# A change to a kernel

A Trainium2 kernel in raw Bass. Each change is traced through the code before it is run; then its result is given, and at the end why.

## The inputs

From the reference program:

~~~python
kernel_name = 'mk_vit_tower_d2_tok_img512_r4_c2bea9'
~~~

The reference program's inputs, by name, type and shape:

~~~text
x: float32 [32, 3, 96, 96]
L0_tok_W_main: float32 [64, 768]
L0_tok_b_main: float32 [64]
L0_tok_W_sx: float32 [16, 768]
L0_tok_b_sx: float32 [16]
L0_tok_W_sy: float32 [16, 768]
L0_tok_b_sy: float32 [16]
L0_tok_ln_g: float32 [128]
L0_tok_ln_b: float32 [128]
L0_attn_Wq: float32 [128, 128]
L0_attn_Wk: float32 [128, 128]
L0_attn_Wv: float32 [128, 128]
L0_attn_Wo: float32 [128, 128]
L0_attn_W1: float32 [512, 128]
L0_attn_b1: float32 [512]
L0_attn_W2: float32 [128, 512]
L0_attn_b2: float32 [128]
L0_attn_g1: float32 [128]
L0_attn_be1: float32 [128]
L0_attn_g2: float32 [128]
L0_attn_be2: float32 [128]
L0_ffn_W1: float32 [128, 128]
L0_ffn_b1: float32 [128]
L0_ffn_W2: float32 [128, 128]
L0_ffn_b2: float32 [128]
L1_attn_K1_w: float32 [128, 128]
L1_attn_K1_b: float32 [128]
L1_attn_Q1_w: float32 [128, 128]
L1_attn_K2_w: float32 [128, 128]
L1_attn_K2_b: float32 [128]
L1_attn_Q2_w: float32 [128, 128]
L1_attn_V_w: float32 [128, 128]
L1_attn_lambda_q1: float32 [8, 1]
L1_attn_lambda_k1: float32 [8, 1]
L1_attn_lambda_q2: float32 [8, 1]
L1_attn_lambda_k2: float32 [8, 1]
L1_attn_gn_w: float32 [128]
L1_attn_gn_b: float32 [128]
L1_attn_out_w: float32 [128, 128]
L1_attn_out_b: float32 [128]
L1_ffn_ln1_g: float32 [128]
L1_ffn_ln1_b: float32 [128]
L1_ffn_wq: float32 [128, 128]
L1_ffn_wk: float32 [128, 128]
L1_ffn_wv: float32 [128, 128]
L1_ffn_wo: float32 [128, 128]
L1_ffn_ln2_g: float32 [128]
L1_ffn_ln2_b: float32 [128]
L1_ffn_wr: float32 [128, 64]
L1_ffn_w1: float32 [64, 128, 512]
L1_ffn_b1: float32 [64, 512]
L1_ffn_w2: float32 [64, 512, 128]
L1_ffn_b2: float32 [64, 128]
~~~

## The kernel

This version passes the check below. Parts that the changes do not touch are left out, as marked.

~~~python
from contextlib import ExitStack
import numpy as np
import concourse.bass as bass
from concourse import mybir
ALU = mybir.AluOpType
ACT = mybir.ActivationFunctionType
F32 = mybir.dt.float32
BF16 = mybir.dt.bfloat16
U32 = mybir.dt.uint32
AX_X = mybir.AxisListType.X
D = 128
H = 8
HD = D // H
QUADS = 4
IMG = 32
CH, PX, GRID = 3, 16, 6
SEQ = GRID * GRID
T = IMG * SEQ
NB = 4
IB = IMG // NB
TB = T // NB
TP = 96
TPB = TB // TP
NT = T // TP
PAIRS = IB // 2
HALF = 64
SROWS = HALF + SEQ
F0 = 512
FC = F0 // D
E, FF = 64, 512
CAP = 2 * (T * 2 // E)
SLOTS = E * CAP
ST = SLOTS // D
XW = D + 2
RING = 11
CHUNKS = (2, 6, 8, 8, 8, 8, 8, 8, 8)
NX = 4
NY = 8
LAG = 2
PART = 64
HEAD_WARM = 12
PACE = 3
WORK = 17088
WARM = 10
EPS = 1e-5
NOWHERE = 1.0e6
GSIZE = D // 4 * SEQ
CONST = {}
_at = 0
for _name, _n in (("ident", D), ("swap", D), ("order", D), ("group", D), ("parity", 2), ("cos", SEQ), ("sin", SEQ),
                  ("iota_e", E), ("before", TP), ("ones", TP), ("ids", 2 * NT)):
    CONST[_name] = (_at, _n)
    _at += _n
CONST_COLS = _at
BLOCKS = {}
_at = 0
for _name, _n in (("tok", 6), ("L0_attn_Wq", 1), ("L0_attn_Wq_rot", 1), ("L0_attn_Wk", 1), ("L0_attn_Wk_rot", 1),
                  ("L0_attn_Wv", 1), ("L0_attn_Wo", 1), ("L0_attn_W1", FC), ("L0_attn_W2", FC),
                  ("L0_ffn_W1", 1), ("L0_ffn_W2", 1), ("L1_attn_Q1_w", 1), ("L1_attn_K1_w", 1), ("L1_attn_Q2_w", 1),
                  ("L1_attn_K2_w", 1), ("L1_attn_V_w", 1), ("L1_attn_out_w", 1), ("L1_ffn_wq", 1), ("L1_ffn_wk", 1),
                  ("L1_ffn_wv", 1), ("L1_ffn_wo", 1)):
    BLOCKS[_name] = (_at, _n)
    _at += _n
NBLOCKS = _at
ROWS = ["L0_tok_ln_g", "L0_tok_ln_b", "L0_attn_g1", "L0_attn_be1", "L0_attn_b2", "L0_attn_g2", "L0_attn_be2",
        "L0_ffn_b2", "L1_attn_out_b", "L1_ffn_ln2_g", "L1_ffn_ln2_b"]
COLS = ["L0_attn_g1", "L0_attn_be1", "L0_ffn_b1", "L1_attn_K1_b", "L1_attn_K2_b", "L1_attn_gn_w", "L1_attn_gn_b",
        "L1_ffn_ln1_g", "L1_ffn_ln1_b", "L1_ffn_ln2_g", "L1_ffn_ln2_b"]
NCOLS = len(COLS) + FC + 1
LAMBDAS = ["L1_attn_lambda_q1", "L1_attn_lambda_k1", "L1_attn_lambda_q2", "L1_attn_lambda_k2"]
def constants():
    c = np.zeros((D, CONST_COLS), np.float32)
    def put(name, value):
        a, n = CONST[name]
        value = np.asarray(value, np.float32)
        c[:value.shape[0], a:a + n] = value
    put("ident", np.eye(D))
    f = np.arange(D)
    q, r = f // 32, f % 32
    partner = np.where(r < 16, f ^ 32, -1)
    swap = np.zeros((D, D))
    swap[partner[r < 16], f[r < 16]] = 1
    put("swap", swap)
    order = np.zeros((D, D))
    order[f, np.where(r < 16, 64 + 16 * q + r, 16 * q + r - 16)] = 1
    put("order", order)
    put("group", (f[:, None] // 32 == f[None, :] // 32))
    put("parity", np.stack([(f // HD) % 2 == 0, (f // HD) % 2 == 1], 1))
    half = HD // 2
    inv = (np.float32(1.0) / np.float32(10000.0) ** (np.arange(0, HD, 2, dtype=np.float32) / np.float32(HD)))
    angle = (np.arange(SEQ, dtype=np.float32)[:, None] * inv.astype(np.float32)[None, :]).astype(np.float32)
    d = f % HD
    put("cos", np.cos(angle)[:, d % half].T)
    put("sin", (np.sin(angle)[:, d % half] * np.where(d < half, -1.0, 1.0)).T)
    put("iota_e", np.tile(np.arange(E), (D, 1)))
    t = np.arange(TP)
    put("before", t[:, None] < t[None, :])
    put("ones", np.ones((D, TP)))
    ids = np.zeros((TP, NT, 2))
    n = np.arange(NT)[None, :]
    for k in range(2):
        ids[:, :, k] = 2 * ((n // TPB * TP + t[:, None]) * TPB + n % TPB) + k
    put("ids", ids.reshape(TP, -1))
    return c
def packed(ins):
    put = {"const": constants()}
    x = ins["x"].reshape(NB, IB, CH, GRID, PX, GRID, PX).transpose(2, 4, 6, 0, 1, 3, 5)
    put["patches"] = x.reshape(6, D, NB, TB).transpose(1, 2, 0, 3)
    hp = PX // 2
    w = np.zeros((QUADS, 2, PX, CH, PX, PX), ins["x"].dtype)
# ... lines 111 to 124 left out
    put["weights"] = np.concatenate([blocks[name].reshape(-1, D, D) for name in BLOCKS]).transpose(1, 0, 2)
    bias = np.stack([np.stack([ins["L0_tok_b_sx" if q < 2 else "L0_tok_b_sy"], ins["L0_tok_b_main"][PX * q:PX * q + PX]])
                     for q in range(QUADS)]).reshape(1, D)
    put["cols"] = np.concatenate([ins[name].reshape(1, D) for name in COLS] + [ins["L0_attn_b1"].reshape(FC, D), bias]).T
# ... lines 129 to 136 left out
ORDERS_FOUND = {
# ... lines 138 to 250 left out
def plan(engine):
    return [tuple((w.split(":")[0], int(w.split(":")[1]))) for w in ORDERS_FOUND[engine].split()]
ENGINES = ("pe", "act", "dve", "pool")
SOFT = ("rope_scores", "dif_scores", "dif_scores2", "moe_scores")
JOBS = {"tok_z": 1, "tok_shift": 1, "tok_turn": 1,
# ... lines 256 to 260 left out
def build(nc, ins, out):
    ORDER = {engine: plan(engine) for engine in ENGINES}
# ... lines 263 to 275 left out
    def counts(engine, steps):
        found, total = {}, 0
        for stage, b in ORDER[engine]:
            if stage in steps:
                total += steps[stage]
                found[stage, b] = total
        return found
    def by_part(engine, names):
        return {(s.split("_")[0], b): n for (s, b), n in counts(engine, dict.fromkeys(names, 1)).items()}
# ... lines 285 to 299 left out
    with ctx:
        def sb(name, shape, dt=F32):
            return ctx.enter_context(nc.sbuf_tensor(name, shape, dt))
        def sem(name):
            return ctx.enter_context(nc.semaphore(name))
        SC = PAIRS * 2 * SEQ
        scores = ctx.enter_context(nc.psum_tensor("scores", [D, QUADS, 512], F32))
        banks = [ctx.enter_context(nc.psum_tensor(f"bank{i}", [D, 512], F32)) for i in range(4)]
        bank_full = [sem(f"bank{i}_full") for i in range(4)]
        ring = sb("ring", [D, RING, 1024])
        cst = sb("cst", [D, CONST_COLS])
        def const(name, rows=D):
            a, n = CONST[name]
            return cst[0:rows, a:a + n]
        work = sb("work", [D, WORK])
        class Share:
            def __init__(self):
                self.at = 0
            def take(self, shape, dt=F32):
                n = int(np.prod(shape))
                a = work[:, self.at:self.at + n]
                self.at += n
                assert self.at <= WORK, self.at
                names = "abcdef"[:len(shape)]
                return a.rearrange(f"p ({' '.join(names)}) -> p {' '.join(names)}", **dict(zip(names, shape)))
# ... lines 325 to 341 left out
        xrows = third.take([E, XW])
        xe = third.take([NX, CAP])
        hT = third.take([NX, FC, CAP])
        ys = third.take([NY, D])
        gmT = third.take([NB, TB])[0:E]
        yT = third.take([NX, CAP])
# ... lines 348 to 393 left out
        xslot = nc.dram_tensor("slot_rows", [SLOTS, XW], F32, kind="Internal").ap()
        ytok = nc.dram_tensor("expert_rows", [2 * T, D], F32, kind="Internal").ap()
# ... lines 396 to 403 left out
        S = {n: sem(n) for n in names}
# ... lines 405 to 411 left out
        def bank(job):
            n = job_number[job]
            return banks[n % 4]
        def fill(pe, job):
            n = job_number[job]
            if n >= 4:
                name, count = taken(jobs[n - 4])
                pe.wait_ge(S[name], count)
            return banks[n % 4]
        def filled(job):
            return bank_full[job_number[job] % 4]
        def read(eng, job):
            n = job_number[job]
            eng.wait_ge(bank_full[n % 4], n // 4 + 1)
            return banks[n % 4]
# ... lines 427 to 449 left out
            def __init__(self, eng, s):
                self.eng, self.s, self.n = eng, s, 0
            def step(self, ins):
                ins.then_inc(self.s, 1)
                self.n += 1
            def link(self, ins):
                self.step(ins)
                self.eng.wait_ge(self.s, self.n)
            def settle(self):
                self.eng.wait_ge(self.s, self.n)
        def block_of(name, i=0):
            return wT[:, BLOCKS[name][0] + i, :]
        def row(name):
            return rows[:, ROWS.index(name), :].unsqueeze(1).broadcast_to([TP, TPB, D])
        def col(name):
            i = COLS.index(name)
            return cols[:, i:i + 1]
        def tiles(t, b):
            return t[:, TPB * b:TPB * b + TPB, :]
        def x_of(stage, b):
            return xT[:, 1 if stage.startswith("mix") else 0, b % 2, :]
        def grid(ap):
            return ap.rearrange("p (i r c) -> p i r c", r=GRID, c=GRID)
        def back_of(b):
            return ring[0:TP, b, 0:TPB * 2 * D].rearrange("p (n c) -> p n c", n=TPB)
        block = ctx.enter_context(nc.Block())
        @block.sync
        def _(sp):
# ... lines 478 to 480 left out
            sp.dma_start(cols[:, :], ins["cols"]).then_inc(S["cols_in"], 16)
            sp.dma_start(cst[:, :], ins["const"]).then_inc(S["const_in"], 16)
            for b in range(1, NB):
                sp.dma_start(patchT[:, b, :, :], ins["patches"][:, b, :, :]).then_inc(x_in[b], 16)
# ... lines 485 to 502 left out
            for c in range(len(CHUNKS)):
                at = slice(chunk_at[c], chunk_at[c + 1])
                sp.dma_start(xrows[0:CAP, at, :], xslot.rearrange("(s e) c -> s e c", e=E)[:, at, :]).then_inc(rows_here[c], 16)
            for e in range(RING, E):
                s = e % RING
                sp.wait_ge(S["y_full"], e - RING + 1)
                sp.dma_start(ring[:, s, :], ins["experts"][e]).then_inc(w_here[s], 16)
            sp.wait_ge(S["ys_ready"], E)
            for i in range(NY):
                sp.wait_ge(ys_gone[i], 16 * (E // NY))
            for b in range(NB):
                sp.dma_start(back_of(b).rearrange("p n c -> p (n c)"), ytok.rearrange("(b p m) c -> b p (m c)", b=NB, p=TP)[b]
                             ).then_inc(back_in[b], 16)
            for b in range(NB):
                sp.wait_ge(S["final_ready"], b + 1)
                sp.dma_start(out.rearrange("i s c -> (i s) c").rearrange("(n p) c -> p n c", p=TP)[:, TPB * b:TPB * b + TPB, :],
                             tiles(res, b)).then_inc(S["stored"], 16)
            sp.wait_ge(S["stored"], 16 * NB)
        @block.gpsimd
        def _(pool):
# ... lines 523 to 530 left out
            pool.wait_ge(S["const_in"], 16)
            pool.tensor_copy(before16[:, :], const("before", TP)).then_inc(S["before_made"], 1)
            def rsqrt(stage, b, twice=False):
                pool.wait_ge(S["var"], var_of[stage, b])
# ... lines 535 to 542 left out
                if not twice:
                    pool.tensor_tensor(n, n, r, ALU.mult).then_inc(S["rstd_ready"], 1)
                    return
                st.step(pool.tensor_tensor(n, n, r, ALU.mult))
# ... lines 547 to 550 left out
            for stage, b in ORDER["pool"]:
# ... lines 552 to 567 left out
                if stage == "tok_norm_a" and b == NB - 1:
                    pool.wait_ge(S["z_biased"], NB)
                    pool.memset(probs[:, :, :, :, :, SEQ:HALF], 0.0).then_inc(S["probs_pads"], 1)
                if stage == "src_norm_a" and b == NB - 1:
                    pool.wait_ge(x_in[NB - 1], 16)
                    st.link(pool.memset(mid[:, :, :], 0.0))
                    for k in range(2):
                        pool.dma_start(ytok.rearrange("(k p n) c -> k p (n c)", k=2, p=TP)[k], mid[:, :, :].rearrange("p n c -> p (n c)")
                                       ).then_inc(S["zero_in"], 16)
                if stage == "tok_norm_b":
                    pool.wait_ge(S["normed"], normed_count["tok", b])
                    if b == 0:
                        pool.wait_ge(S["rows_in"], 16)
                    st.link(pool.tensor_tensor(tiles(h, b), tiles(h, b), row("L0_tok_ln_g"), ALU.mult))
                    pool.tensor_tensor(tiles(h, b), tiles(h, b), row("L0_tok_ln_b"), ALU.add).then_inc(S["h_norm"], 1)
                if stage == "x2_norm_b":
                    pool.wait_ge(S["normed"], normed_count["x2", b])
                    st.link(pool.tensor_tensor(tiles(norm, b), tiles(norm, b), row("L0_attn_g2"), ALU.mult))
                    pool.tensor_tensor(tiles(norm, b), tiles(norm, b), row("L0_attn_be2"), ALU.add).then_inc(S["x2_ready"], 1)
                if stage == "rt_gate" and b < NB - 1:
                    pool.wait_ge(S["picked"], b + 1)
                    pool.wait_ge(S["run_ready"], b + 1)
# ... lines 590 to 596 left out
                if stage == "rt_count":
                    t = slice(TPB * b, TPB * b + TPB)
                    if b >= 2:
                        pool.wait_ge(slots_sent[b - 2], 16 * 2 * TPB)
                    st.link(pool.tensor_copy(xrow[:, b % 2, :, :, D], const("ids", TP).rearrange("p (n k) -> p n k", k=2)[:, t, :]))
                    pool.wait_ge(S["rows_doubled"], b + 1)
                    if b == 0:
# ... lines 604 to 606 left out
                    for n in range(TPB):
                        for k in range(2):
                            pool.indirect_dma_start(out=xslot[:, :], out_offset=bass.IndirectOffsetOnAxis(ap=flat_u[:, TPB * b + n, k:k + 1], axis=0),
                                                    in_=xrow[:, b % 2, n, k, :], in_offset=None, bounds_check=SLOTS - 1, oob_is_err=False
                                                    ).then_inc(slots_sent[b] if b < NB - 1 else last_sent[2 * n + k], 16)
                if stage == "rope_qk":
                    pool.wait_ge(S["rot_parts"], 4 * b + 2)
# ... lines 614 to 616 left out
                if stage == "gn_rstd":
                    pool.wait_ge(S["gn_back"], b + 1)
                    im = slice(IB * b, IB * b + IB)
                    st.link(pool.tensor_scalar(gn_s[:, 3, im], gn_s[:, 3, im], EPS, None, ALU.add))
                    st.link(pool.tensor_tensor(gn_s[:, 3, im], gn_s[:, 3, im], minus_half[:, 0:1].broadcast_to([D, IB]), ALU.pow))
                    pool.tensor_scalar(gn_s[:, 3, im], gn_s[:, 3, im], col("L1_attn_gn_w"), 0.0, ALU.mult, ALU.add
                                       ).then_inc(S["gn_ready"], 1)
                if stage == "x1_affine":
# ... lines 625 to 628 left out
                    pool.wait_ge(S["normed"], normed_count["x1", b])
                    st.link(pool.tensor_tensor(tiles(mid, b), tiles(norm, b), row("L0_attn_g1"), ALU.mult))
                    pool.tensor_tensor(tiles(mid, b), tiles(mid, b), row("L0_attn_be1"), ALU.add).then_inc(S["affine_ready"], 1)
            for e in range(E):
                pool.wait_ge(S["put_ready"], chunk_of[e] + 1)
                pool.wait_ge(S["ys_ready"], e + 1)
                pool.indirect_dma_start(out=ytok[:, :], out_offset=bass.IndirectOffsetOnAxis(ap=put_u[:, e:e + 1], axis=0),
                                        in_=ys[0:CAP, e % NY, :], in_offset=None, bounds_check=2 * T - 1, oob_is_err=False
                                        ).then_inc(ys_gone[e % NY], 16)
        @block.tensor
        def _(pe):
            def mm(o, a, b, start=True, stop=True):
                return nc.tensor.matmul(o, a, b, start=start, stop=stop)
            def turn(stage, b):
                job = (stage, b, 0)
                o = fill(pe, job)
                pe.wait_ge(S["normed"], normed_count[stage.split("_")[0], b])
                for i in range(TPB):
                    source = {"src_turn": src[:, TPB * b + i, :], "rt_turn": xrow[:, b % 2, i, 0, 0:D]}.get(stage, norm[:, TPB * b + i, :])
                    last = nc.tensor.transpose(o[:, TP * i:TP * i + TP], source, const("ident")[0:TP, 0:TP])
                last.then_inc(filled(job), 1)
            def features(job, w, b, n=None):
                o = fill(pe, job)
                x = x_of(job[0], b) if job[0] in ("net_in", "mix_in") else xTp[:, b % 2, 0:IB, 0:SEQ]
                mm(o[:, 0:TB], w, x).then_inc(filled(job), 1)
            def tokens(job, lhs, rhs_list, width=D, open_=False):
                o = banks[job_number[job] % 4] if open_ else fill(pe, job)
                for i in range(TPB):
                    for k, rhs in enumerate(rhs_list):
                        last = mm(o[0:TP, width * i:width * i + width], lhs(k, i), rhs, start=(k == 0 and not open_),
                                  stop=(k == len(rhs_list) - 1 and (i == TPB - 1 or not open_)))
                last.then_inc(filled(job), 1)
            def biased(job, name):
                o = fill(pe, job)
                pe.wait_ge(S["rows_in"], 16)
                mm(o[0:TP, 0:TPB * D], const("ones")[0:1, :], rows[0:1, ROWS.index(name), :].unsqueeze(1).broadcast_to([1, TPB, D]),
                   start=True, stop=False)
            def values(stage, b, w):
                part = {"rope_v": "src", "dif_v": "dif", "moe_v": "moe"}[stage]
                pe.wait_ge(S["x_turned"], turned_count[part, b])
                for half in range(2):
                    job = (stage, b, half)
                    o = fill(pe, job)
                    for i in range(IB // 2):
                        at = IB // 2 * half + i
                        last = mm(o[:, D * i:D * i + D], xTp[:, b % 2, at:at + 2, :].rearrange("p i s -> p (i s)"), w)
                    last.then_inc(filled(job), 1)
            def score(stage, b, s):
                n = soft_n[stage, b]
                if n >= 1:
                    pe.wait_ge(S["exp_in"], n)
                else:
                    pe.wait_ge(S["scores_zero"], 1)
                for p in range(PAIRS):
                    for a in range(2):
                        t = SEQ * (2 * p + a)
                        for q in range(QUADS):
                            last = mm(scores[HALF * a:HALF * a + SEQ, q, 2 * SEQ * p:2 * SEQ * (p + 1)],
                                      qT[32 * q:32 * q + 32, b % 2, s, t:t + SEQ], kM[32 * q:32 * q + 32, b % 2, s, :, t:t + SEQ])
                last.then_inc(S["s_full"], 1)
            def flip(stage, b):
                name = stage.split("_")[0]
                n = flip_n[name + str(b)]
                if name == "dif":
                    pe.wait_ge(S["mixed"], b + 1)
                else:
                    pe.wait_ge(S["probs_ready"], probs_count[name + "_sums", b])
                if n == 0:
                    pe.wait_ge(S["probs_pads"], 1)
                for p in range(PAIRS):
                    job = (stage, b, p)
                    o = fill(pe, job)
                    for q in range(QUADS):
                        last = nc.tensor.transpose(o[:, SROWS * q:SROWS * (q + 1)],
                                                   probs[0:SROWS, n % 2, q, p, :, :].rearrange("p a k -> p (a k)"),
                                                   const("ident")[0:SROWS, 0:SROWS])
                    last.then_inc(filled(job), 1)
            def weigh(stage, b):
# ... lines 707 to 720 left out
            for _ in range(WARM):
                mm(banks[3][:, 0:D], idle[:, :], idle[:, :])
            for stage, b in ORDER["pe"]:
                def ctx_tile(k, i):
                    return ctxT[:, TB * b + TP * i:TB * b + TP * i + TP]
                if stage == "tok_z":
                    if b == 0:
                        pe.wait_ge(S["patch_weights_in"], 16)
                        pe.wait_ge(S["first_patches_in"], 16)
                    else:
                        pe.wait_ge(x_in[b], 16)
                    job = (stage, b, 0)
# ... lines 733 to 738 left out
                elif stage == "tok_shift":
# ... lines 740 to 743 left out
                    o = fill(pe, job)
                    mm(o[:, 0:TB], const("swap"), zraw[:, TB * b:TB * b + TB]).then_inc(filled(job), 1)
                elif stage == "tok_turn":
                    pe.wait_ge(S["tok_added"], b + 1)
                    tokens((stage, b, 0), lambda k, i: tokT[:, TB * b + TP * i:TB * b + TP * i + TP], [const("order")])
                elif stage in ("src_turn", "x1_turn", "mix_turn", "dif_turn", "moe_turn", "rt_turn"):
                    turn(stage, b)
# ... lines 751 to 769 left out
                elif stage in ("rope_out", "moe_out"):
                    pe.wait_ge(S["ctx_ready"], ctx_count[stage.replace("out", "pv"), b])
                    tokens((stage, b, 0), ctx_tile, [block_of("L0_attn_Wo") if stage == "rope_out" else block_of("L1_ffn_wo")])
                elif stage == "net_in":
                    pe.wait_ge(S["x_turned"], turned_count["x1", b])
# ... lines 775 to 800 left out
                elif stage == "gn_sum":
                    job = (stage, b, 0)
                    o = fill(pe, job)
                    pe.wait_ge(S["gn_stat"], gn_n[stage, b])
                    mm(o[:, 0:IB], const("group"), gn_s[:, 0, IB * b:IB * b + IB]).then_inc(filled(job), 1)
                elif stage == "gn_var":
                    job = (stage, b, 0)
                    o = fill(pe, job)
                    pe.wait_ge(S["gn_stat"], gn_n[stage, b])
                    mm(o[:, 0:IB], const("group"), gn_s[:, 2, IB * b:IB * b + IB]).then_inc(filled(job), 1)
                elif stage == "dif_out":
                    biased((stage, b, 0), "L1_attn_out_b")
# ... lines 813 to 815 left out
                    pe.wait_ge(S["x_turned"], turned_count["moe", b])
                    for j in range(2):
                        features((stage, b, j), block_of(("L1_ffn_wq", "L1_ffn_wk")[j]), b)
                elif stage == "moe_v":
                    values(stage, b, block_of("L1_ffn_wv"))
                elif stage == "moe_scores":
                    pe.wait_ge(S["q_ready"], q_count["moe_qk", b])
                    pe.wait_ge(S["k_ready"], k_count["moe_qk", b])
                    score(stage, b, 0)
                elif stage == "rt_logits":
                    if b == 0:
                        pe.wait_ge(S["late_in"], 48)
                        pe.wait_ge(S["before_made"], 1)
                    pe.wait_ge(S["x_turned"], turned_count["rt", b])
                    tokens((stage, b, 0), lambda k, i: x_of(stage, b)[:, TP * i:TP * i + TP], [wr[:, :]], width=E)
                elif stage == "rt_count":
                    pe.wait_ge(S["picked"], b + 1)
                    pe.wait_ge(S["run_ready"], b + 1)
                    job = (stage, b, 0)
                    o = fill(pe, job)
                    for i in range(TPB):
                        to = o[0:TP, E * i:E * i + E]
                        mm(to, before16[:, :], oh_both[:, TPB * b + i, :], start=True, stop=False)
                        for j in range(i):
                            mm(to, ones16[:, :], oh_both[:, TPB * b + j, :], start=False, stop=False)
                        last = mm(to, ones16[:, :], run[:, b, :], start=False, stop=True)
                    last.then_inc(filled(job), 1)
            def bias_turn(b):
                pe.wait_ge(S["gm_ready"], b + 1)
                if b >= 1:
                    pe.wait_ge(S["gmT_ready"], b)
                for i in range(TPB):
                    last = nc.tensor.transpose(scores[0:E, 3, TP * i:TP * i + TP], gm[:, TPB * b + i, :], const("ident")[0:TP, 0:TP])
                last.then_inc(S["gm_turned"], 1)
            def bias(b, o):
                pe.wait_ge(S["gmT_ready"], b + 1)
                for i in range(TPB):
                    last = mm(o[0:TP, D * i:D * i + D], gmT[:, b, TP * i:TP * i + TP], b2nat[:, :])
                last.then_inc(S["bias_full"], 1)
            def x_turn(e):
                pe.wait_ge(rows_here[chunk_of[e]], 16)
                if e >= 2:
                    pe.wait_ge(S["xe_ready"], e - 1)
                nc.tensor.transpose(banks[2 + e % 2][:, 0:CAP], xrows[0:CAP, e, 0:D], const("ident")[0:CAP, 0:CAP]
                                    ).then_inc(bank_full[2 + e % 2], 1)
            def stay_awake(n):
                for _ in range(n):
                    mm(scores[:, 0, 0:D], wT[:, 0, :], wT[:, 1, :])
            pe.wait_ge(S["exp_in"], len(soft_n))
            for b in range(4):
                jobs_left = [n for n in range(len(jobs)) if n % 4 == b]
                name, count = taken(jobs[jobs_left[-1]])
                pe.wait_ge(S[name], count)
            bias_turn(0)
            bias_turn(1)
            bias(0, banks[0])
            bias_turn(2)
            bias(1, banks[1])
            bias_turn(3)
            bias(2, scores[:, 2, :])
            bias(3, scores[:, 3, :])
            for n in range(2 * TPB):
                pe.wait_ge(last_sent[n], 16)
                stay_awake(PACE)
            stay_awake(HEAD_WARM)
            def y_turn(g):
                pe.wait_ge(S["yT_ready"], g + 1)
                if g >= 2:
                    pe.wait_ge(S["ys_ready"], g - 1)
                nc.tensor.transpose(banks[g % 2][0:CAP, D:2 * D], yT[:, g % NX, :], const("ident")).then_inc(S["y_turned"], 1)
            x_turn(0)
            x_turn(1)
            for e in range(E + LAG + 1):
                if e + 2 < E:
                    x_turn(e + 2)
                f = e - LAG
                if f >= 1:
                    y_turn(f - 1)
                if e < E:
                    pe.wait_ge(S["xe_ready"], e + 1)
                    pe.wait_ge(w_here[e % RING], 16 * (e // RING + 1))
                    if e == 2:
                        pe.wait_ge(S["bias_added"], 3)
                    if e >= 3:
                        pe.wait_ge(S["h_full"], e - 2)
                    for c in range(FC):
                        for u in range(0, D, PART):
                            last = mm(scores[u:u + PART, e % 3, CAP * c:CAP * c + CAP], ring[:, e % RING, D * c + u:D * c + u + PART],
                                      xe[:, e % NX, :])
                    last.then_inc(S["h_in"], 1)
                if 0 <= f < E:
                    pe.wait_ge(S["h_full"], f + 1)
                    pe.wait_ge(S["bias_added"], min(f + 1, 2))
                    if f >= 2:
                        pe.wait_ge(S["yT_ready"], f - 1)
                    for c in range(FC):
                        for u in range(0, D, PART):
                            last = mm(banks[f % 2][u:u + PART, 0:CAP], ring[:, f % RING, FF + D * c + u:FF + D * c + u + PART],
                                      hT[:, f % NX, c, :], start=(c == 0), stop=(c == FC - 1))
                    last.then_inc(S["y_full"], 1)
        @block.scalar
        def _(act):
            def go(o, i, f=ACT.Copy, **kw):
                return nc.scalar.activation(o, i, f, **kw)
            act.wait_ge(S["idle_made"], 1)
            go(sm[0:1, 0, 0:1], idle[0:1, 0:1], ACT.Exp)
            for stage, b in ORDER["act"]:
                name = stage.split("_")[0]
                tok = slice(TB * b, TB * b + TB)
                if stage == "rope_v" and b == NB - 1:
                    act.wait_ge(S["lam_ready"], 1)
                    go(lambdas[:, 0:2, :], lambdas[:, 0:2, :], ACT.Exp).then_inc(S["lam_ready"], 1)
                if stage == "tok_z":
                    if b == 0:
                        act.wait_ge(S["cols_in"], 16)
                    job = (stage, b, 0)
                    o = read(act, job)
                    go(zraw[:, tok], o[:, 0:TB]).then_inc(S["z_raw"], 1)
                    go(tokT[:, tok], o[:, 0:TB], ACT.Identity, bias=tok_bias[:, 0:1]).then_inc(S["z_biased"], 1)
                elif stage == "tok_turn":
                    o = read(act, (stage, b, 0))
                    go(tiles(h, b), o[0:TP, 0:TPB * D].rearrange("p (n c) -> p n c", c=D)).then_inc(S["tok_back"], 1)
                elif stage.endswith("_norm_b"):
# ... lines 939 to 943 left out
                    for g in range(TPB * b, TPB * b + TPB):
                        to = xrow[:, b % 2, g - TPB * b, 0, 0:D] if name == "rt" else dst[:, g, :]
                        last = go(to, source[:, g, :], ACT.Identity, scale=rstd[:, g, 0:1], bias=rstd[:, g, 2:3])
                    if name == "moe":
# ... lines 948 to 952 left out
                elif stage in ("src_turn", "mix_turn", "dif_turn"):
                    job = (stage, b, 0)
                    o = read(act, job)
                    dst, again, u = x_of(stage, b), None, o[:, 0:TB]
                    if stage != "mix_turn":
                        dst, again, u = xTp[:, b % 2, 0:IB, 0:SEQ], xTp[:, b % 2, IB, 0:SEQ], u.rearrange("p (i s) -> p i s", s=SEQ)
# ... lines 959 to 973 left out
                elif stage == "rope_qk":
                    act.wait_ge(S["k_full"], b + 1)
                    for a in range(2):
                        go(kM[:, b % 2, 0, a, :], kT[:, b % 2, :], ACT.Identity, scale=const("parity")[:, a:a + 1]).then_inc(S["k_ready"], 1)
                elif stage in ("rope_v", "dif_v", "moe_v"):
                    if stage == "rope_v" and b == 0:
                        act.wait_ge(S["v_pads"], 1)
                    for half in range(2):
# ... lines 982 to 984 left out
                        for a in range(2):
                            r = slice(HALF * a, HALF * a + HALF)
                            v5 = vd[r, b % 2, :, :].rearrange("p i (q a d) -> p i q a d", q=QUADS, a=2)[:, :, :, a, :]
                            o5 = o[r, :].rearrange("p (i q a d) -> p i q a d", i=IB // 2, q=QUADS, a=2)[:, :, :, a, :]
                            n = IB // 2 - (1 if a and half else 0)
                            ins_ = go(v5[:, i0 + a:i0 + a + n], o5[:, 0:n])
                            if a and half:
                                ins_ = go(v5[:, 0], o5[:, n])
                            ins_.then_inc(S["v_ready"], 1)
                elif stage in ("dif_qk", "moe_qk"):
                    if stage == "dif_qk" and b == 0:
                        act.wait_ge(S["mask_ready"], 4)
                    for j in range(JOBS[stage]):
# ... lines 998 to 1000 left out
                        if j % 2 == 0:
                            ins_ = go(qT[:, b % 2, s, :], o[:, 0:TB])
                            ins_.then_inc(S["q_ready"], 1)
                        else:
                            for a in range(2):
                                if stage == "dif_qk":
                                    ins_ = go(kM[:, b % 2, s, a, :], o[:, 0:TB], ACT.Identity, scale=const("parity")[:, a:a + 1],
                                              bias=masked_bias[:, s, a:a + 1])
                                else:
                                    ins_ = go(kM[:, b % 2, s, a, :], o[:, 0:TB], ACT.Identity, scale=const("parity")[:, a:a + 1])
                                ins_.then_inc(S["k_ready"], 1)
                elif stage in ("rope_scores", "dif_scores", "dif_scores2", "moe_scores"):
# ... lines 1013 to 1016 left out
                elif stage in ("rope_flip", "dif_flip", "moe_flip"):
                    for p in range(PAIRS):
                        job = (stage, b, p)
                        o = read(act, job)
                        both = bass.AP(o[:, :].tensor, o[:, :].offset, [list(o[:, :].ap[0]), [SROWS, QUADS], [HALF, 2], [1, SEQ]])
                        go(pT[:, flip_n[name + str(b)] % 2, :, p, :, :], both).then_inc(S["pT_ready"], 1)
                elif stage in ("rope_pv", "dif_pv", "moe_pv"):
# ... lines 1024 to 1049 left out
            for e in range(E):
                if e >= NX:
                    act.wait_ge(S["y_full"], e - NX + 1)
                act.wait_ge(S["h_in"], e + 1)
                for c in range(FC):
                    ins_ = go(hT[:, e % NX, c, :], scores[:, e % 3, CAP * c:CAP * c + CAP], ACT.Gelu_apprx_tanh, bias=b1T[:, c, e:e + 1])
                ins_.then_inc(S["h_full"], 1)
        @block.vector
        def _(dve):
            v = nc.vector
            st = Steps(dve, S["dve_step"])
            v.memset(idle[:, :], 1.0).then_inc(S["idle_made"], 1)
            v.memset(scores[:, :, :], 0.0).then_inc(S["scores_zero"], 1)
            moments_n = 0
            def moments(b, source):
                nonlocal moments_n
                if moments_n >= 2:
                    dve.wait_ge(S["var"], moments_n - 1)
                u = moments_n % 2
                moments_n += 1
                for i in range(TPB):
                    st.step(v.bn_stats(stats[:, u, i, :], source(i)))
                st.settle()
                for i in range(TPB):
                    last = v.bn_aggr(mv[:, TPB * b + i, :], stats[:, u, i, :])
                return last
            def of(t, b):
                return lambda i: t[:, TPB * b + i, :]
            softs = list(soft_n)
            for stage, b in ORDER["dve"]:
# ... lines 1080 to 1083 left out
                if stage == "tok_norm_a" and b == 1:
                    dve.wait_ge(S["lambdas_in"], 16)
                    st.link(v.tensor_tensor(lambdas[:, 0, :], lambdas[:, 0, :], lambdas[:, 1, :], ALU.mult))
                    v.tensor_tensor(lambdas[:, 1, :], lambdas[:, 2, :], lambdas[:, 3, :], ALU.mult).then_inc(S["lam_ready"], 1)
                if stage == "tok_shift":
                    job = (stage, b, 0)
# ... lines 1090 to 1106 left out
                elif stage == "rope_qk":
# ... lines 1108 to 1110 left out
                    for n in range(2):
                        for dst, table, j in ((rot_a, "cos", 2 * n), (rot_b, "sin", 2 * n + 1)):
                            job = (stage, b, j)
                            o = read(dve, job)
                            v.tensor_tensor(dst[:, n, :].rearrange("p (i s) -> p i s", s=SEQ), o[:, 0:TB].rearrange("p (i s) -> p i s", s=SEQ),
                                            const(table).unsqueeze(1).broadcast_to([D, IB, SEQ]), ALU.mult).then_inc(S["rot_parts"], 1)
                elif stage in ("rope_scores", "dif_scores", "dif_scores2", "moe_scores"):
                    if stage == "dif_scores" and b == 0:
                        dve.wait_ge(S["lam_ready"], 2)
                        st.link(v.tensor_tensor(lam[:, :], lambdas[:, 0, :], lambdas[:, 1, :], ALU.subtract))
                        st.link(v.tensor_scalar(lam[:, :], lam[:, :], 0.2, None, ALU.add))
                    n = soft_n[stage, b]
                    u = n % 2
                    dve.wait_ge(S["s_full"], n + 1)
                    sc = scores[0:SROWS, :, 0:SC].rearrange("p q (a k) -> p q a k", k=SEQ)
                    m3 = mx[:, u, :].rearrange("p (q a) -> p q a", q=QUADS)
                    st.link(v.tensor_reduce(m3, sc, AX_X, ALU.max))
                    if n >= 2:
                        last_stage, last_b = softs[n - 2]
                        if last_stage.startswith("dif"):
                            dve.wait_ge(S["mixed"], last_b + 1)
                        else:
                            dve.wait_ge(S["probs_ready"], probs_count[last_stage.replace("scores", "sums"), last_b])
                    e4 = ex[0:SROWS, u, :, :].rearrange("p q (a k) -> p q a k", k=SEQ)
                    v.tensor_tensor(e4, sc, m3.unsqueeze(3).broadcast_to([SROWS, QUADS, 2 * PAIRS, SEQ]), ALU.subtract
                                    ).then_inc(S["exp_in"], 1)
                elif stage in ("rope_sums", "dif_sums", "dif_sums2", "moe_sums"):
                    n = soft_n[stage.replace("sums", "scores"), b]
                    u = n % 2
                    dve.wait_ge(S["exp_done"], n + 1)
# ... lines 1141 to 1143 left out
                    if stage == "dif_sums2":
                        st.link(v.reciprocal(s3, s3))
                        s4 = sm[:, u, :].rearrange("p (q i a) -> p q i a", q=QUADS, a=2)
                        l4 = lam[:, :].rearrange("p (q a) -> p q a", a=2).unsqueeze(2).broadcast_to([SROWS, QUADS, PAIRS, 2])
                        v.tensor_tensor(s4, s4, l4, ALU.mult).then_inc(S["sums_ready"], 1)
                    else:
                        v.reciprocal(s3, s3).then_inc(S["sums_ready"], 1)
                    dve.wait_ge(S["sums_ready"], n + 1)
                    f = flip_n[name + str(b)]
                    if stage[:3] != "dif" and f >= 2:
                        dve.wait_ge(S["pT_ready"], PAIRS * (f - 1))
                    to = e4 if stage[:3] == "dif" else probs[0:SROWS, f % 2, :, :, :, 0:SEQ].rearrange("p q a b k -> p q (a b) k")
                    v.tensor_tensor(to, e4, s3.unsqueeze(3).broadcast_to([SROWS, QUADS, 2 * PAIRS, SEQ]), ALU.mult
                                    ).then_inc(S["map_scaled" if stage[:3] == "dif" else "probs_ready"], 1)
                elif stage == "dif_mix":
                    f = flip_n["dif" + str(b)]
# ... lines 1160 to 1183 left out
                elif stage == "gn_sum":
                    dve.wait_ge(S["ctx_ready"], NB + b + 1)
                    v.tensor_reduce(gn_s[:, 0, im], ctxT[:, tok].rearrange("p (i s) -> p i s", s=SEQ), AX_X, ALU.add
                                    ).then_inc(S["gn_stat"], 1)
                elif stage == "gn_center":
                    c3 = ctxT[:, tok].rearrange("p (i s) -> p i s", s=SEQ)
                    o = read(dve, ("gn_sum", b, 0))
                    v.tensor_scalar(gn_s[:, 1, im], o[:, 0:IB], 1.0 / GSIZE, None, ALU.mult).then_inc(S["gn_mean_back"], 1)
                    dve.wait_ge(S["gn_mean_back"], b + 1)
                    v.tensor_tensor(c3, c3, gn_s[:, 1, im].unsqueeze(2).broadcast_to([D, IB, SEQ]), ALU.subtract
# ... lines 1194 to 1198 left out
                elif stage == "gn_rstd":
                    o = read(dve, ("gn_var", b, 0))
                    v.tensor_scalar(gn_s[:, 3, im], o[:, 0:IB], 1.0 / GSIZE, None, ALU.mult).then_inc(S["gn_back"], 1)
                elif stage == "gn_apply":
                    dve.wait_ge(S["gn_ready"], b + 1)
                    c3 = ctxT[:, tok].rearrange("p (i s) -> p i s", s=SEQ)
                    v.tensor_tensor(c3, c3, gn_s[:, 3, im].unsqueeze(2).broadcast_to([D, IB, SEQ]), ALU.mult
                                    ).then_inc(S["gn_scaled"], 1)
                elif stage == "rt_logits":
# ... lines 1208 to 1215 left out
                    st.link(v.tensor_copy(top_f[:, t, :], top_i[:, t, 0:2]))
                    st.link(v.tensor_tensor(oh[:, t, :, :], const("iota_e", TP).unsqueeze(1).unsqueeze(1).broadcast_to([TP, TPB, 2, E]),
                                            top_f[:, t, :].unsqueeze(3).broadcast_to([TP, TPB, 2, E]), ALU.is_equal))
                    v.tensor_tensor(oh_both[:, t, :], oh[:, t, 0, :], oh[:, t, 1, :], ALU.add).then_inc(S["picked"], 1)
                elif stage == "rt_gate":
                    dve.wait_ge(S["gate_exp"], b + 1)
                    st.link(v.tensor_scalar(gate[:, t, 3], gate[:, t, 2], 1.0, None, ALU.add))
                    st.link(v.reciprocal(gate[:, t, 0], gate[:, t, 3]))
                    st.link(v.tensor_tensor(gate[:, t, 1], gate[:, t, 2], gate[:, t, 0], ALU.mult))
                    if b >= 2:
                        dve.wait_ge(slots_sent[b - 2], 16 * 2 * TPB)
                    v.tensor_copy(xrow[:, b % 2, :, :, D + 1], gate[:, t, 0:2]).then_inc(S["gate_in"], 1)
                elif stage == "rt_count":
                    o = read(dve, (stage, b, 0))
                    cnt = o[0:TP, 0:TPB * E].rearrange("p (n e) -> p n e", e=E).unsqueeze(2).broadcast_to([TP, TPB, 2, E])
                    st.link(v.tensor_tensor(cum[:, :, :, :], cnt, oh[:, t, :, :], ALU.mult))
                    v.tensor_reduce(pos[:, t, :], cum[:, :, :, :], AX_X, ALU.add).then_inc(S["placed"], 1)
                    dve.wait_ge(S["placed"], b + 1)
                    v.scalar_tensor_tensor(flat_u[:, t, :], pos[:, t, :], float(E), top_f[:, t, :], ALU.mult, ALU.add
                                           ).then_inc(S["slot_ready"], 1)
                    dve.wait_ge(S["gate_in"], b + 1)
                    st.link(v.scalar_tensor_tensor(kept_gate[:, t, :], pos[:, t, :], float(CAP), gate[:, t, 0:2], ALU.is_lt, ALU.mult))
                    st.link(v.tensor_tensor(oh[:, t, :, :], oh[:, t, :, :], kept_gate[:, t, :].unsqueeze(3).broadcast_to([TP, TPB, 2, E]), ALU.mult))
                    v.tensor_tensor(gm[:, t, :], oh[:, t, 0, :], oh[:, t, 1, :], ALU.add).then_inc(S["gm_ready"], 1)
            def bias_in(b):
                dve.wait_ge(S["gm_turned"], b + 1)
                v.tensor_copy(gmT[:, b, :], scores[0:E, 3, 0:TB]).then_inc(S["gmT_ready"], 1)
            def bias_add(b, o):
                t = slice(TPB * b, TPB * b + TPB)
                dve.wait_ge(S["h_summed"], b + 1)
                dve.wait_ge(S["bias_full"], b + 1)
                v.tensor_tensor(h[:, t, :], o[0:TP, 0:TPB * D].rearrange("p (n c) -> p n c", c=D), h[:, t, :], ALU.add
                                ).then_inc(S["bias_added"], 1)
            def x_in_place(e):
                if e >= NX:
                    dve.wait_ge(S["h_in"], e - NX + 1)
                i = 2 + e % 2
                dve.wait_ge(bank_full[i], len([n for n in range(len(jobs)) if n % 4 == i]) + e // 2 + 1)
                v.tensor_scalar(xe[:, e % NX, :], banks[i][:, 0:CAP], col("L1_ffn_ln2_g"), col("L1_ffn_ln2_b"), ALU.mult, ALU.add
                                ).then_inc(S["xe_ready"], 1)
            for b in range(NB):
                bias_in(b)
            for b in range(NB):
                dve.wait_ge(S["out_added"], out_count["moe_out", b])
                v.tensor_tensor(tiles(h, b), tiles(h, b), tiles(src, b), ALU.add).then_inc(S["h_summed"], 1)
            bias_add(0, banks[0])
            bias_add(1, banks[1])
            bias_add(2, scores[:, 2, :])
            bias_add(3, scores[:, 3, :])
            x_in_place(0)
            x_in_place(1)
            for e in range(E + LAG + 1):
                if e + 2 < E:
                    x_in_place(e + 2)
                if e < E and e == chunk_at[chunk_of[e]]:
                    at = slice(e, chunk_at[chunk_of[e] + 1])
                    dve.wait_ge(rows_here[chunk_of[e]], 16)
                    v.tensor_copy(put_u[:, at], xrows[0:CAP, at, D]).then_inc(S["put_ready"], 1)
                g = e - LAG - 1
                if g >= 0:
                    if g >= NY:
                        dve.wait_ge(ys_gone[g % NY], 16 * (g // NY))
                    dve.wait_ge(S["y_turned"], g + 1)
                    v.tensor_scalar(ys[0:CAP, g % NY, :], banks[g % 2][0:CAP, D:2 * D], xrows[0:CAP, g, D + 1:D + 2], None, ALU.mult
                                    ).then_inc(S["ys_ready"], 1)
                f = e - LAG
                if 0 <= f < E:
                    dve.wait_ge(S["y_full"], f + 1)
                    if f >= NX:
                        dve.wait_ge(S["y_turned"], f - NX + 1)
                    v.tensor_copy(yT[:, f % NX, :], banks[f % 2][:, 0:CAP]).then_inc(S["yT_ready"], 1)
            for b in range(NB):
                t = slice(TPB * b, TPB * b + TPB)
                dve.wait_ge(S["bias_added"], b + 1)
                dve.wait_ge(back_in[b], 16)
                y = back_of(b)
                st.link(v.tensor_tensor(res[:, t, :], h[:, t, :], y[:, :, 0:D], ALU.add))
                v.tensor_tensor(res[:, t, :], res[:, t, :], y[:, :, D:2 * D], ALU.add).then_inc(S["final_ready"], 1)
def kernel(**inputs):
    import numpy as _np
    import concourse.bacc as _bacc
    from concourse import mybir as _mybir
    from concourse.bass_utils import run_bass_kernel_spmd as _run
    nc = _bacc.Bacc("TRN2", target_bir_lowering=False, num_devices=1)
    arrays, args = {}, {}
    for name, value in packed({name: _np.asarray(a) for name, a in inputs.items()}).items():
        a = _np.ascontiguousarray(value)
        arrays[f"in_{name}"] = a
        args[name] = nc.dram_tensor(f"in_{name}", a.shape, _mybir.dt.from_np(a.dtype), kind="ExternalInput").ap()
    out = nc.dram_tensor("out_0", (IMG, SEQ, D), F32, kind="ExternalOutput").ap()
    build(nc, args, out)
    r = _run(nc, [arrays], core_ids=[0])
    return r.results[0]["out_0"]
~~~

## The check

Each version is built for the chip and then run in the instruction-level simulator with its race detector on. The run must end, and the outputs must be finite and agree with the reference within bounds. A version can fail by a data race, a semaphore race, a deadlock, NaN or inf, wrong values, a read of memory that it has not written, or a refusal by the build. The simulator fills memory that was never written with NaN and refuses most reads of bytes that still belong to an earlier tile. The race detector takes semaphore waits and drains, with what follows from them, as order. Queue order serves between TensorE's matmuls and transposes, except in the row-tile case below; on another engine it does not order a compute instruction's write after an earlier compute instruction's read, whatever the distance. It also counts as data races, when nothing orders them, two engines on one PSUM bank and 32-partition quadrant, reads included; two matmuls from different row tiles of one tiling mode into one bank and quadrant; and two Pool instructions in which different Q7 cores both read or both write the same 16 partitions, the cores being counted from each operand's start partition. A wait on an engine's compute instruction covers its earlier compute instructions. Most reads of SBUF or PSUM bytes last written under another tensor's name are refused, padding included.

## Change 1, to the kernel above

~~~diff
--- before.py
+++ after.py
@@ -37,6 +37,7 @@
 NX = 4
 NY = 8
 LAG = 2
+YLAG = 2
 PART = 64
 HEAD_WARM = 12
 PACE = 3
@@ -885,12 +886,12 @@
                 nc.tensor.transpose(banks[g % 2][0:CAP, D:2 * D], yT[:, g % NX, :], const("ident")).then_inc(S["y_turned"], 1)
             x_turn(0)
             x_turn(1)
-            for e in range(E + LAG + 1):
+            for e in range(E + LAG + YLAG):
                 if e + 2 < E:
                     x_turn(e + 2)
                 f = e - LAG
-                if f >= 1:
-                    y_turn(f - 1)
+                if f >= YLAG:
+                    y_turn(f - YLAG)
                 if e < E:
                     pe.wait_ge(S["xe_ready"], e + 1)
                     pe.wait_ge(w_here[e % RING], 16 * (e // RING + 1))
@@ -1264,14 +1265,14 @@
             bias_add(3, scores[:, 3, :])
             x_in_place(0)
             x_in_place(1)
-            for e in range(E + LAG + 1):
+            for e in range(E + LAG + YLAG):
                 if e + 2 < E:
                     x_in_place(e + 2)
                 if e < E and e == chunk_at[chunk_of[e]]:
                     at = slice(e, chunk_at[chunk_of[e] + 1])
                     dve.wait_ge(rows_here[chunk_of[e]], 16)
                     v.tensor_copy(put_u[:, at], xrows[0:CAP, at, D]).then_inc(S["put_ready"], 1)
-                g = e - LAG - 1
+                g = e - LAG - YLAG
                 if g >= 0:
                     if g >= NY:
                         dve.wait_ge(ys_gone[g % NY], 16 * (g // NY))
~~~

### Trace

1. The diff, hunk by hunk.
- Hunk 1: adds `YLAG = 2`.
- Hunk 2 (TensorE): the loop runs E+LAG+YLAG = 68 trips instead of 67; `y_turn(f - YLAG)` replaces `y_turn(f - 1)`. Touches `banks[g % 2][0:CAP, D:2*D]`, `yT` slots, `yT_ready`, `ys_ready`, `y_turned`.
- Hunk 3 (VectorE): 68 trips; `g = e - LAG - YLAG` = e-4. Touches the read of `banks[g % 2][0:CAP, D:2*D]`, `ys`, `ys_gone`, `y_turned`, `ys_ready`.

2. Shapes. T = 1152, CAP = 2*(2304//64) = 36. The transpose output covers partitions 0..35 (quadrants 0 and 1), columns 128..255. The second-layer matmuls write `banks[f % 2][u:u + PART, 0:CAP]` for u = 0, 64, so all four quadrants, columns 0..35.

3. Counts. TensorE: f = e-2; y_turn runs for f = 2..65 (e = 4..67), so g = 0..63: 64 increments of `y_turned`. VectorE: g = 0..63 for e = 4..67: 64 increments of `ys_ready`, which meets `sp.wait_ge(S["ys_ready"], E)`. The totals agree.

4. TensorE order per trip: x_turn(e+2), y_turn(e-4), h matmuls e, y matmuls f = e-2. Before the change, y_turn(f-1) used bank (f-1)%2, the other bank from the matmuls of f. Now y_turn(f-2) uses bank (f-2)%2 = f%2, the same bank.
- e=4: y_turn(0) in bank0; y matmuls f=2 in bank0.
- e=35: y_turn(31) in bank1; f=33 in bank1.
- e=65: y_turn(61) in bank1; f=63 in bank1.
- e=66, 67: y_turn(62), y_turn(63), no matmuls.

5. Can the waits deadlock? At e=4, y_turn(0) waits `yT_ready >= 1`. VectorE gives that at its e=2 after `y_full >= 1`, from TensorE e=2. Then the f=2 matmuls wait `h_full >= 3`, `bias_added >= 2`, `yT_ready >= 1`, all supplied by earlier trips. VectorE e=4 waits `y_turned >= 1` and `y_full >= 3`, both from TensorE e=4. At e=6, y_turn(2) waits `yT_ready >= 3` and `ys_ready >= 1`, both from VectorE e=4. `x_turn(e+2)` waits `xe_ready >= e+1`, from VectorE trip e-2. `ys_gone` depends on Pool, which waits for `ys_ready` of g-8. Every printed wait points backwards, so there is no cycle.

6. `yT` slots. y_turn(g) reads slot g%4 after `yT_ready >= g+1`. The overwrite by copy f has `dve.wait_ge(S["y_turned"], f - NX + 1)`: f=4 waits for `y_turned >= 1`, which is y_turn(0), the reader of slot 0. That line closes the slot reuse.

7. Transpose write against VectorE reads of the same bank. y_turn(g) follows the copy of `banks[g % 2][:, 0:CAP]` for f=g through `yT_ready >= g+1`, and the ys read of g-2 through `ys_ready >= g-1`. The next VectorE read of that bank is ys(g), behind `y_turned >= g+1`; copy f=g+2 sits behind `y_full >= g+3`. The transpose is ordered on both sides.

8. Does anything order the ys read of g against the matmuls of f = g+2? Take g=0, e=4.
- The read is `v.tensor_scalar(ys[0:CAP, 0, :], banks[0][0:CAP, D:2 * D], ...)`. Its preceding waits are `y_turned >= 1`, `h_in >= 3` and the `bank_full` count in x_in_place(6), and earlier `y_full >= 2`. All come from TensorE instructions issued before the f=2 matmuls. The wait `y_full >= 3` stands after this read.
- The matmuls `mm(banks[0][u:u + PART, 0:CAP], ...)` wait on `h_full >= 3`, `bias_added >= 2` and `yT_ready >= f - 1` = 1. That last count is the copy of f=0 at VectorE e=2, earlier than the ys read. The h matmuls ahead of them wait `xe_ready >= 5`, which is x_in_place(4), also VectorE e=2. `h_full >= 3` traces through ScalarE to `h_in >= 3` only.
- In the passing code the ys read of g=f-2 ran at VectorE trip f+1-... more exactly trip e=g+3, and y_turn(f-1) did not cover it either by `ys_ready >= f-2`; that needs checking in the next step.

9. Check of that remark. In the old code at g=0, f=2: y_turn(0) at TensorE e=3, ys(0) at VectorE e=3, matmuls f=2 at TensorE e=4 after y_turn(1) and the h matmuls of e=4. TensorE e=4 begins with x_turn(6), waiting `xe_ready >= 5` (VectorE e=2). y_turn(1) waits `yT_ready >= 2`: the copy f=1 at VectorE e=3, issued after ys(0). That wait covered ys(0). In the new code TensorE e=4 waits only `yT_ready >= 1`, and ys(0) has moved to VectorE e=4, so the cover is gone.

10. The two accesses use different columns of bank0 but share quadrants 0 and 1. The Trainium skill, "PSUM — Partial Sum Buffer", states that two engines on one bank and quadrant collide even at disjoint columns, and the check counts this as a data race. It recurs for g = 0..61 (f up to 63). The `start=True` matmul clears bits, not data, so the transposed values would survive.

11. Space and operands: no new tensors or instruction forms. `xrows` column D+1 for g was already awaited through `rows_here` at trip `chunk_at`, no later than g.

12. Weighing. No deadlock, count mismatch or build issue appears in the printed lines. The only fault is the unordered VectorE read of bank0 against the TensorE writes of f=2, missing a wait on every schedule and first met at e=4. The forecast is a data race on a PSUM bank.

Verdict before the run: it fails with a data race (chance of passing: 4 in 100).

### Result

The version failed with a data race.

~~~text
PsumBankConflict: PSUM bank conflict (core 0): DVE READ(bank0) and the earlier PE WRITE(bank0) both use PSUM bank 4, partitions 0-31, and nothing orders them: the earlier instruction is PE instruction #1647 and engine DVE is only synchronized with PE instructions through #1636.
Prior Instruction I-3159 :  PE Matmult out=[dt.float32@bank0_set:[[512, 64], [1, 72]]] in=[dt.float32@work_set+9256:[[17088, 128], [1, 72]], dt.float32@ring_set+2688:[[11264, 128], [1, 64]]] start_tensor_calc=False stop_tensor_calc=False tile_size=(128, 64) tile_position=(0, 0) 
Current Instruction I-6705 : DVE TensorScalarPtr wait:S[y_turned]>=1 out=[dt.float32@work_set+9760:[[17088, 72], [1, 128]]] in=[dt.float32@bank0_set+128:[[512, 72], [1, 128]], dt.float32@work_set+129:[[17088, 72], [1, 1]]] op0=AluOpType.mult reverse0=False op1=AluOpType.bypass reverse1=False apply_transpose=False is_tensor_scalar_addr=False is_scalar_tensor_tensor=False is_tensor_tensor_scan=False negate_second_output=False  update:S[ys_ready]++1
~~~

## Trying a fix

Steps 8 and 9 found this: PE #1647 is the `f = 2`, `c = 1` matmul and the DVE read is `ys(0)`, synchronized only through #1636. Its 72 partitions correct step 2's 36. The second-layer matmuls need `ys_ready >= f - 1`, placed there so `YLAG = 2` stays.

~~~diff
--- before.py
+++ after.py
@@ -910,4 +910,5 @@
                     if f >= 2:
                         pe.wait_ge(S["yT_ready"], f - 1)
+                        pe.wait_ge(S["ys_ready"], f - 1)
                     for c in range(FC):
                         for u in range(0, D, PART):
~~~

The count `f - 1` names `ys(f - 2)`, the last read of that bank before the matmuls write it. Deadlock is the new risk: VectorE makes that read in trip `f + 2` after `y_turned >= f - 1`, from a transpose issued earlier in the same TensorE trip, and before its `y_full >= f + 1` wait. `ys_gone` points eight slots back. No cycle or further bank reuse is visible, so a pass is likely. Chance of passing: 95 in 100.

The patched version passed the check.

The run confirms that `ys_ready >= f - 1` orders each `ys(f - 2)` read before the matmuls that write its bank, without a deadlock; the patched version was not run on a chip. It cures the fault and keeps `YLAG = 2`. It gives up overlap: the second-layer matmuls now wait for the read made in the same trip. The wait could also stand right after `y_turn(f - YLAG)`, before the h matmuls.

## Why change 1 failed

The deciding rule comes from the check and agrees with the Trainium skill, "PSUM — Partial Sum Buffer": two engines on one bank and quadrant collide, even at disjoint columns. In the original kernel, `y_turn(1)` waited `yT_ready >= 2`, a copy issued after the read of g=0, and so protected these lines. By that page, an overlap on a chip raises `PSUM_COLLISION` and mostly gives the reader wrong data (not run).

The trace in hindsight. Steps 8 and 9 decided it and hold: the first names the unordered pair, the second the lost cover. The passing run bears them out, since one wait on `ys_ready` was enough.

Step 2 is false: "CAP = 2*(2304//64) = 36" is 72. The transpose output therefore covers partitions 0..71, quadrants 0 to 2, and the matmuls write columns 0..71, not "0..35".

Step 10 inherits this: "share quadrants 0 and 1" should read quadrants 0, 1 and 2. The cause is unaffected.

Step 11 rests on `chunk_at` and `chunk_of`, whose definitions are left out. The recurrence for g = 1..61 follows from the code; the failing run stopped at g=0.

To carry over. When a pipeline lag changes on stages that share alternating PSUM banks (`g % 2`, `f % 2`), recompute which bank and quadrants each engine's accesses use, in the same trip and in neighbouring ones. For each pair on two engines that shares a bank and a quadrant, find the wait that orders them, including a wait on another semaphore that covered the read only through its place in the queue.
